# A change to a kernel

A Trainium2 kernel in raw Bass for eight cores. Each change is traced through the code before it is run; then its result is given, and at the end why.

## The inputs

From the reference program:

~~~python
kernel_name = 'mk_macaron_d1_jaxref_r8_aea259'
_drawn_inputs = setup_inputs
def setup_inputs(seed: int=0):
    np.random.seed(seed)
    _w = jnp.asarray
    def _L0_attn_setup():
        import jax, jax.numpy as jnp
        import numpy as np
        NUM_HEADS = 16
        key = jax.random.key(seed)
        ks = jax.random.split(key, 11)
        B, S, D = (4, 128, 128)
        M = 128
        hd = D // NUM_HEADS
        s = 0.02
        return {'x': jax.random.normal(ks[0], (B, S, D), jnp.float32), 'Wq': jax.random.normal(ks[1], (D, D), jnp.float32) * s, 'bq': jax.random.normal(ks[2], (D,), jnp.float32) * s, 'Wk': jax.random.normal(ks[3], (D, D), jnp.float32) * s, 'bk': jax.random.normal(ks[4], (D,), jnp.float32) * s, 'Wv': jax.random.normal(ks[5], (D, D), jnp.float32) * s, 'bv': jax.random.normal(ks[6], (D,), jnp.float32) * s, 'Wo': jax.random.normal(ks[7], (D, D), jnp.float32) * s, 'bo': jax.random.normal(ks[8], (D,), jnp.float32) * s, 'rel_k': jax.random.normal(ks[9], (2 * M + 1, hd), jnp.float32), 'rel_v': jax.random.normal(ks[10], (2 * M + 1, hd), jnp.float32)}
    _L0_attn_in = _L0_attn_setup()
    def _L0_ffn_setup():
        import jax, jax.numpy as jnp
        import numpy as np
        HIDDEN = 128
        INTER = 512
        key = jax.random.key(seed)
        k1, k2, k3, k4, k5 = jax.random.split(key, 5)
        hidden_states = jax.random.normal(k1, (4, 256, HIDDEN), dtype=jnp.float32)
        W1 = jax.random.normal(k2, (HIDDEN, INTER), dtype=jnp.float32) * (1.0 / np.sqrt(HIDDEN))
        b1 = jax.random.normal(k3, (INTER,), dtype=jnp.float32) * 0.02
        W2 = jax.random.normal(k4, (INTER, HIDDEN), dtype=jnp.float32) * (1.0 / np.sqrt(INTER))
        b2 = jax.random.normal(k5, (HIDDEN,), dtype=jnp.float32) * 0.02
        return {'hidden_states': hidden_states, 'W1': W1, 'b1': b1, 'W2': W2, 'b2': b2}
    _L0_ffn_in = _L0_ffn_setup()
    _d = {'L0_attn_x': _L0_attn_in['x'], 'L0_attn_Wq': _L0_attn_in['Wq'], 'L0_attn_bq': _L0_attn_in['bq'], 'L0_attn_Wk': _L0_attn_in['Wk'], 'L0_attn_bk': _L0_attn_in['bk'], 'L0_attn_Wv': _L0_attn_in['Wv'], 'L0_attn_bv': _L0_attn_in['bv'], 'L0_attn_Wo': _L0_attn_in['Wo'], 'L0_attn_bo': _L0_attn_in['bo'], 'L0_attn_rel_k': _L0_attn_in['rel_k'], 'L0_attn_rel_v': _L0_attn_in['rel_v'], 'L0_ffn_W1': _L0_ffn_in['W1'], 'L0_ffn_b1': _L0_ffn_in['b1'], 'L0_ffn_W2': _L0_ffn_in['W2'], 'L0_ffn_b2': _L0_ffn_in['b2']}
    _x0 = _d['L0_attn_x']
    _d['L0_attn_x'] = jax.random.normal(jax.random.fold_in(jax.random.key(seed), 1), (8, 512, 128), dtype=_x0.dtype)
    del _x0
    return _d
def setup_inputs(seed=0):
    import zlib
    import numpy as np
    out = dict(_drawn_inputs(seed))
    spreads = {}
    factors = {'L0_attn_Wq': 6.465,
     'L0_attn_bq': 8.0,
     'L0_attn_Wk': 8.0,
     'L0_attn_bk': 8.0,
     'L0_attn_Wv': 7.096,
     'L0_attn_bv': 8.0,
     'L0_attn_bo': 3.181,
     'L0_attn_rel_k': 5.117,
     'L0_ffn_b1': 5.104,
     'L0_ffn_b2': 3.433}
    for name, (base, spread) in spreads.items():
        noise = np.random.default_rng([zlib.crc32(name.encode()), seed]).standard_normal(out[name].shape)
        drawn = base * np.exp(spread * noise) if base else spread * noise
        out[name] = jnp.asarray(drawn.astype(out[name].dtype))
    for name, factor in factors.items():
        out[name] = (out[name] * factor).astype(out[name].dtype)
    return out
~~~

## The kernel

This version passes the check below. Parts that the changes do not touch are left out, as marked.

~~~python
from contextlib import ExitStack
import numpy as np
import concourse.bass as bass
from concourse import mybir
F32 = mybir.dt.float32
BF16 = mybir.dt.bfloat16
ALU = mybir.AluOpType
ACT = mybir.ActivationFunctionType
AX = mybir.AxisListType.X
CORES = 8
P = 128
S, D = 512, 128
H, HD = 16, 8
INTER = 512
REL = 128
NC = S // P
UQ = 32
UPG = P // UQ
UNITS = S // UQ
COLS = H * UQ
HALF_S = S // 2
EPS = 1e-5
SCALE = float(HD) ** -0.5
PAIRS = [(0, 0), (0, 1), (0, 2), (1, 0), (1, 1), (1, 2), (2, 0), (2, 1)]
PARTS = 3
NP = len(PAIRS)
Q_ROWS = [slice(0, 3), slice(3, 6), slice(6, 8)]
HALF = NP * HD
TR0, TRW = 512, 1024
NEARW = 2 * REL + 1
TV0 = 2 * P - 1
TVW = 3 * P
QUAD = 4
TILES = P // (QUAD * HD)
ROWQ = QUAD * TILES
SUM_ROW = 3 * HD
W_BUFS = 3
FOLD, TOP, EXP, USE = 1, 2, 4, 5
TURNS = UNITS + USE + 2 * UPG
WARM_START, WARM_NORM, WARM_SPLIT, WARM_STACK, WARM_VALUES, WARM_END = 12, (7, 3), 10, 8, 3, (5, 8, 2, 2)
def seat(h):
    return (h // 3, h % 3, 0) if h < 12 else (h - 12, 0, 1)
BY_QUADRANT = sorted(range(H), key=lambda h: (seat(h)[2], seat(h)[1], seat(h)[0]))
# ... lines 44 to 62 left out
def stack_constants():
    p, r = np.arange(P)[:, None], np.arange(P)[None, :]
    i, head, hp, pair = p // 32, (p % 32) // HD, r // HALF, np.array(PAIRS)[r % NP]
    same_d = p % HD == (r % HALF) // NP
    mats = [same_d & (head == 2 * al + hp) & (pair[:, :, operand] == i) for operand in (1, 0) for al in range(2)]
    mats += [same_d & (head == beta) & (pair[:, :, 0] == i) for beta in range(4)]
    return np.ascontiguousarray(np.concatenate(mats, axis=1).astype(np.float32))
CW = small_constants().shape[1]
C_PART, C_OWN = P, P + PARTS
C_SPREAD = C_OWN + 2 * QUAD
C_SEL = C_SPREAD + 4 * P
SEL_K, SEL_Q, SEL_R, SEL_N = 0, 2, 4, 8
def build(nc, x, wqT, wkT, wvT, woT, bq, bk, bv, bo, relk_rows, relv, w1, b1, w2, b2, cst, stk, out):
    with ExitStack() as ctx:
        def sb(name, shape, dt=F32):
            return ctx.enter_context(nc.sbuf_tensor(name, shape, dt))
        def ps(name, shape):
            return ctx.enter_context(nc.psum_tensor(name, shape, F32))
        def sem(name):
            return ctx.enter_context(nc.semaphore(name))
        stack_q = nc.dram_tensor("stack_q", (3, H, HD, NP, S), BF16).ap()
        relv_ext = nc.dram_tensor("relv_ext", (2 * TV0 + 1, HD), F32).ap()
        w1_sb = sb("w1_sb", [P, INTER])
        w2_sb = sb("w2_sb", [P, NC, D])
        wq_sb, wk_sb, wv_sb, wo_sb = (sb(n, [P, D]) for n in ("wq_sb", "wk_sb", "wv_sb", "wo_sb"))
        b1_sb = sb("b1_sb", [P, NC])
        bq_sb, bk_sb = sb("bq_sb", [P, 1]), sb("bk_sb", [P, 1])
        bv_sb, bo_sb, b2_sb = sb("bv_sb", [P, D]), sb("bo_sb", [P, D]), sb("b2_sb", [P, D])
        b2_half = sb("b2_half", [P, D])
        relv_far = sb("relv_far", [P, 2, HD])
        cst_sb = sb("cst_sb", [P, CW])
# ... lines 94 to 114 left out
        qh = sb("qh", [P, 2, H, P], BF16)
        qq = sb("qq", [P, 2, H, P], BF16)
# ... lines 117 to 128 left out
        hT = w[0][:, 3].rearrange("p (i m) t -> p i (m t)", m=NC)
        def room(buf, sizes):
            flat, at = w[buf][:].rearrange("p c h q -> p (c h q)"), np.cumsum([0] + sizes)
            return [flat[:, int(a):int(z)] for a, z in zip(at, at[1:])]
        x_in, xb, relk_f, relk_rest, relk_mix, relk_part, kp, k_rest, q_rest = room(
            1, [S, S, NEARW, NEARW, NEARW, NEARW, PARTS * S // 2, S, S])
        x_in, xb = (t.rearrange("p (c d) -> p c d", c=NC) for t in (x_in, xb))
        relk_part = relk_part.bitcast(BF16)[:, 0:NEARW]
        stk_f, qp, qe, qo, v_raw, v_sum = room(2, [SEL_N * P] + 3 * [PARTS * S // 2] + 2 * [S])
        v_raw, v_sum = (t.rearrange("p (c d) -> p c d", c=NC) for t in (v_raw, v_sum))
        kp, qp, qe, qo = (t.bitcast(BF16).rearrange("p (i s) -> p i s", i=PARTS) for t in (kp, qp, qe, qo))
        ps_s = ps("ps_s", [P, NC * COLS])
        ps_x = ps("ps_x", [P, 4 * 512])
        ps_m = ps_x[:, 0:512]
        ps_r = ps_x[:, 512:1024]
        def ps_o(G):
            return ps_x[:, 1024:1536] if G < NC - 1 else ps_s[:, 3 * COLS:4 * COLS]
        def post(G, i):
            if G == NC - 1:
                bank = (ps_s[:, 2 * COLS:3 * COLS], ps_s[:, 0:COLS], ps_s[:, COLS:2 * COLS], ps_m)[i]
                return bank[:, 0:P]
            return ps_x[:, 1536 + P * i:1536 + P * (i + 1)]
        x_loaded, up_loaded, down_loaded = sem("x_loaded"), sem("up_loaded"), sem("down_loaded")
        qkv_loaded, stk_loaded, relk_loaded = sem("qkv_loaded"), sem("stk_loaded"), sem("relk_loaded")
        ext_made, late_loaded, tv_loaded = sem("ext_made"), sem("late_loaded"), sem("tv_loaded")
        zeros_set, halves_set, zeroed, qeo_zeroed = sem("zeros_set"), sem("halves_set"), sem("zeroed"), sem("qeo_zeroed")
        ones_set, seats_set = sem("ones_set"), sem("seats_set")
        stats, var_made, rstds, xn_made = sem("stats"), sem("var_made"), sem("rstds"), sem("xn_made")
        transposed, xnT_made = sem("transposed"), sem("xnT_made")
        up_done, relu_act, relu_dve, down_done = sem("up_done"), sem("relu_act"), sem("relu_dve"), sem("down_done")
        half_made, xb_made, x1_made, x1_biased = sem("half_made"), sem("xb_made"), sem("x1_made"), sem("x1_biased")
        stk_cast = sem("stk_cast")
        k_done, q_done, v_done = sem("k_done"), sem("q_done"), sem("v_done")
        k_part, q_part = [[sem(f"{n}_part{i}") for i in range(PARTS)] for n in "kq"]
        k_left, q_left, lower_made = sem("k_left"), sem("q_left"), sem("lower_made")
        k_spread, q_spread = [[sem(f"{n}_spread{hf}") for hf in range(2)] for n in "kq"]
        even_odd = sem("even_odd")
        tr_step = sem("tr_step")
        stacked, stack_act, stack_dve = sem("stacked"), sem("stack_act"), sem("stack_dve")
# ... lines 168 to 177 left out
        compacted, rden_made, att_made = sem("compacted"), sem("rden_made"), sem("att_made")
        projected, x2_transposed = sem("projected"), sem("x2_transposed")
        x2_up_done, x2_down_done = sem("x2_up_done"), sem("x2_down_done")
        x2_made, x2_stats, x2_rstd, xn3_made = sem("x2_made"), sem("x2_stats"), sem("x2_rstd"), sem("xn3_made")
        x2_var, x2_biased = sem("x2_var"), sem("x2_biased")
        xn3T_made, h3_made, h3_last, fin_made = sem("xn3T_made"), sem("h3_made"), sem("h3_last"), sem("fin_made")
        out_stored = sem("out_stored")
        x_t = x.rearrange("(t p) d -> p t d", p=P)
        out_t = out.rearrange("(t p) d -> t p d", p=P)
        up_loads = [(cst_sb[:, 0:C_SPREAD], cst[:, 0:C_SPREAD]), (w1_sb[:], w1), (b1_sb[:], b1)]
        relk_loads = [(relk_f, relk_rows)]
        down_loads = [(w2_sb[:], w2.rearrange("(c p) d -> p c d", p=P)), (b2_sb[:], b2)]
        qkv_loads = [(wk_sb[:], wkT), (wq_sb[:], wqT), (bk_sb[:], bk), (bq_sb[:], bq), (wv_sb[:], wvT), (bv_sb[:], bv)]
        late_loads = [(cst_sb[:, C_SPREAD:CW], cst[:, C_SPREAD:CW]), (bo_sb[:], bo), (wo_sb[:], woT)]
        N_LATE = len(late_loads) + 2
        def at_least(e, s, n):
            if n > 0:
                e.wait_ge(s, n)
        def live(G):
            return 0 <= G < NC
        def unit(t, lag):
            return 0 <= t - lag < UNITS
        def stage(t):
            return divmod(t - USE, UPG)
        def lay_values(copy, n):
            src, dst = ((v_raw, v_pad), (v_sum, v_far))[n]
            for place in range(4):
                lo, hi, step = (place, 12, 3) if place < 3 else (12, H, 1)
                c0 = HD * (place % 3)
                copy(dst[:, :, lo:hi:step, c0:c0 + HD],
                     src.rearrange("p c (h d) -> p c h d", d=HD)[:, :, lo:hi:step, :]).then_inc(v_laid[n], 1)
        LAST_HALVES = [slice(NC // 2, NC), slice(0, NC // 2)]
        CHUNK_HALVES = [((0, 1), (2, 3))] * (NC - 1) + [((2, 3), (0, 1))]
        PAIR_A, PAIR_B, PAIR_C = ps_x[:, 0:1024], ps_x[:, 1024:2048], ps_s[:, 0:1024]
        BANK_PAIRS = [PAIR_A, PAIR_B, PAIR_C, PAIR_A, PAIR_B, PAIR_A, PAIR_B]
        BEFORE = {3: 0, 4: 1, 5: 3, 6: 4}
        def stack_round(n):
            if n == 0:
                return [(SEL_Q + a % 2, q3[0:PARTS * 32, a // 2, :]) for a in range(H // 2)], P
            if n < 3:
                return [(SEL_R + h % 4, q3[0:PARTS * 32, h // 4, :]) for h in range(8 * (n - 1), 8 * n)], P
            hf, lo = divmod(n - 3, 2)
            cols = slice(HALF_S * hf, HALF_S * (hf + 1))
            return [(SEL_K + a % 2, k3[0:PARTS * 32, a // 2, cols]) for a in range(4 * lo, 4 * lo + 4)], HALF_S
        def stack_out(n, share):
            rows, bank = slice(HALF * share, HALF * share + HALF), BANK_PAIRS[n]
            if n == 0:
                return (qh[rows, 0].rearrange("r (a hp) q -> r hp a q", hp=2)[:, share],
                        bank[rows].rearrange("r (a q) -> r a q", q=P))
            if n < 3:
                return (qq[rows, 0, 8 * (n - 1):8 * n].rearrange("r h (q two) -> r two h q", two=2)[:, share],
                        bank[rows].rearrange("r (h q two) -> r two h q", h=8, two=2)[:, share])
            hf, lo = divmod(n - 3, 2)
            return (k2[:, 4 * lo + 2 * share:4 * lo + 2 * share + 2, HALF_S * hf:HALF_S * (hf + 1)],
                    bank[:, 512 * share:512 * share + 512].rearrange("p (a s) -> p a s", a=2))
        Q_ROUNDS, ROUNDS = 3, 7
        def spread_rows(hf, n):
            parts3, cols = ((k3, slice(HALF_S * hf, HALF_S * (hf + 1))), (q3, slice(0, P)))[n]
            return [(parts3[:, b, cols], slice(32 * b, 32 * b + 32), cols) for b in range(4)]
        block = ctx.enter_context(nc.Block())
        @block.sync
        def _(sp):
            sp.dma_start(x_in, x_t).then_inc(x_loaded, 16)
            for loads, loaded in ((up_loads, up_loaded), (relk_loads, relk_loaded), (down_loads, down_loaded),
                                  ([(stk_f, stk)], stk_loaded), (qkv_loads, qkv_loaded), (late_loads, late_loaded)):
                for dst, src in loads:
                    sp.dma_start(dst, src).then_inc(loaded, 16)
            for n in range(2):
                sp.dma_start(relv_far[:, n, :],
                             bass.AP(relv.tensor, n * 2 * REL * HD, [[0, P], [1, HD]])).then_inc(late_loaded, 16)
            mid = TV0 - REL
            sp.dma_start(relv_ext[mid:mid + NEARW, :], relv).then_inc(ext_made, 16)
            sp.dma_start(relv_ext[0:mid, :], bass.AP(relv.tensor, 0, [[0, mid], [1, HD]])).then_inc(ext_made, 16)
            sp.dma_start(relv_ext[mid + NEARW:, :],
                         bass.AP(relv.tensor, 2 * REL * HD, [[0, mid], [1, HD]])).then_inc(ext_made, 16)
            sp.wait_ge(ext_made, 48)
            sp.dma_start(tv[:], bass.AP(relv_ext.tensor, 0, [[HD, P], [1, TVW * HD]])).then_inc(tv_loaded, 16)
            for i, pairs in enumerate(Q_ROWS):
                sp.wait_ge(even_odd, 2 * (i + 1))
                for n, src in enumerate((qp, qe, qo)):
                    sp.dma_start(stack_q[n].rearrange("h d c s -> (h d) c s")[:, pairs, P:S],
                                 src[:, i:i + 1, P:S].to_broadcast([P, len(range(NP)[pairs]), S - P])
                                 ).then_inc(q_stored, 16)
            sp.wait_ge(q_stored, 16 * 3 * PARTS)
            for g in range(1, NC):
                at_least(sp, scored, NC * UPG * (g - 1))
                q = slice(P * g, P * g + P)
                for hp in range(2):
                    rows = slice(HALF * hp, HALF * hp + HALF)
                    sp.dma_start(qh[rows, g % 2].rearrange("r (a hp) q -> r hp a q", hp=2)[:, hp],
                                 stack_q[0].rearrange("(a hp) d c s -> hp (d c) a s", hp=2)[hp][:, :, q]
                                 ).then_inc(q_ready[g], 16)
                    sp.dma_start(qq[rows, g % 2], stack_q[1 + hp].rearrange("h d c s -> (d c) h s")[:, :, q]
                                 ).then_inc(q_ready[g], 16)
            for G in range(NC):
                sp.wait_ge(fin_made, G + 1)
                sp.dma_start(out_t[G], out_sb[G][:]).then_inc(out_stored, 16)
            sp.wait_ge(out_stored, 16 * NC)
        @block.tensor
        def _(pe):
            def transpose_half(i, hf):
                for m in (2 * hf, 2 * hf + 1):
                    pe.wait_ge(xn_made, NC * i + m + 1)
                    mm = pe.transpose(ps_x[:, 512 * hf + P * (m % 2):512 * hf + P * (m % 2) + P], xn4[i][:, m, :], ident)
                mm.then_inc(transposed, 1)
            def warm(n, bank):
                for _ in range(n):
                    pe.matmul(bank, zeros[:, 0:P], zeros[:], start=True, stop=True)
            def stack(n):
                if n in BEFORE:
                    pe.wait_ge(stack_act, BEFORE[n] + 1)
                    at_least(pe, stack_dve, BEFORE[n] + 1 - Q_ROUNDS)
                mats, width = stack_round(n)
                for k, (mat, parts) in enumerate(mats):
                    mm = pe.matmul(BANK_PAIRS[n][:, width * k:width * (k + 1)], stk_bf[0:PARTS * 32, mat, :], parts,
                                   start=True, stop=True)
                mm.then_inc(stacked, 1)
            def scores(t, chunks):
                g, j = divmod(t, UPG)
                if j == 0 and g > 0 and 0 in chunks:
                    pe.wait_ge(q_ready[g], 64)
                for c in chunks:
# ... lines 300 to 313 left out
                    else:
                        j0 = TRW - P if c > g else 0
                        mm = pe.matmul(bank, tr[:, j0:j0 + P], qq[:, g % 2, :, UQ * j:UQ * j + UQ],
                                       start=False, stop=True, skip_group_check=True)
                    mm.then_inc(scored, 1)
            def turn(u):
                pe.wait_ge(maxed, u + 1)
                at_least(pe, max_copied, u)
                for b in range(UPG):
                    mm = pe.transpose(ps_m[:, P * b:P * b + P], mx[u % 2][:, P * b:P * b + P], ident)
                mm.then_inc(max_turned, 1)
            def spread_max(u):
                pe.wait_ge(top_made, u + 1)
                for b in range(UPG):
                    mm = pe.transpose(ps_m[:, P * b:P * b + P], top[u % 2][:, b:b + 1].to_broadcast([P, P]), ident)
                mm.then_inc(max_known, 1)
            def values(G, chunks):
                first, last = CHUNK_HALVES[G][0][0], CHUNK_HALVES[G][1][-1]
# ... lines 332 to 344 left out
                if last in chunks:
                    mm.then_inc(w_read, 1)
            def relative(u):
                G, j = divmod(u, UPG)
# ... lines 349 to 355 left out
                for op in range(UQ // ROWQ * j, UQ // ROWQ * (j + 1)):
                    for c in near:
                        for jj in range(TILES):
                            q0 = ROWQ * op + QUAD * jj
                            i0 = P * (c - G) - q0 + TV0 - (QUAD - 1)
                            mm = pe.matmul(ps_r[32 * jj:32 * jj + 32, H * QUAD * op:H * QUAD * (op + 1)],
                                           tv[:, HD * i0:HD * (i0 + QUAD)], w[G % W_BUFS][:, c, :, q0:q0 + QUAD],
                                           start=(c == near[0]), stop=(c == near[-1]))
                mm.then_inc(rel_done, 1)
            def select(G):
                pe.wait_ge(masked, 2 * (G + 1))
                for n in range(0, H, 4):
                    for pair in range(2):
                        for h in BY_QUADRANT[n:n + 4]:
                            quad, place, region = seat(h)
                            cols = ps_o(G)[32 * quad:32 * quad + 32, P * region:P * region + P]
                            mm = pe.matmul(cols.rearrange("p (o a r) -> p o a r", a=2, r=2 * QUAD)[:, :, pair],
                                           sel[:, pair, place, :], rown[:, h].rearrange("p (o r) -> p o r", r=2 * QUAD),
                                           start=False, stop=(region == 1 and pair == 1), skip_group_check=True)
                mm.then_inc(o_done, 1)
            def compact(G):
                pe.wait_ge(o_copied, G + 1)
                if G < NC - 1:
                    at_least(pe, fin_made, G)
                for n, rows in enumerate((spread, gather)):
                    for region in range(2):
                        mm = pe.matmul(post(G, n), rows[:, region, :], o_sb[:, region, :],
                                       start=(region == 0), stop=(region == 1))
                    mm.then_inc(compacted, 1)
            def project(G):
                pe.wait_ge(att_made, G + 1)
                pe.matmul(post(G, 0), attT[:], wo_sb[:], start=True, stop=True).then_inc(projected, 1)
            def transpose_x2(G):
                pe.wait_ge(xn3_made, G + 1)
                pe.transpose(post(G, 0), xn3[:], ident).then_inc(x2_transposed, 1)
            def up(G):
                pe.wait_ge(xn3T_made, G + 1)
                for i in range(NC):
                    mm = pe.matmul(post(G, i), w1_sb[:, P * i:P * i + P], xn3T[:], start=True, stop=True)
                    if i == NC - 1 or G == NC - 1:
                        mm.then_inc(x2_up_done, 1)
            def down(G):
                if G < NC - 1:
                    pe.wait_ge(h3_made, G + 1)
                for i in range(NC):
                    if G == NC - 1:
                        pe.wait_ge((h3_made, h3_last)[i % 2], (G + 1, 1)[i % 2] + i // 2)
                    mm = pe.matmul(post(G, 0), h3T[G % 2][:, i, :], w2_sb[:, i, :], start=(i == 0), stop=(i == NC - 1))
                mm.then_inc(x2_down_done, 1)
            pe.wait_ge(zeros_set, 1)
            warm(WARM_START, ps_s[:, 0:S])
            pe.wait_ge(up_loaded, 16 * len(up_loads))
            for hf in range(2):
                transpose_half(0, hf)
            for hf in range(2):
                pe.wait_ge(xnT_made, hf + 1)
                for i in range(NC):
                    mm = pe.matmul(ps_s[:, HALF_S * (NC * hf + i):HALF_S * (NC * hf + i + 1)], w1_sb[:, P * i:P * i + P],
                                   xnT[0][:, HALF_S * hf:HALF_S * (hf + 1)], start=True, stop=True)
                    if i % 2 == 1:
                        mm.then_inc(up_done, 1)
            pe.wait_ge(down_loaded, 16 * len(down_loads))
            for hf in range(2):
                pe.wait_ge(relu_act, hf + 1)
                pe.wait_ge(relu_dve, hf + 1)
                for m in (2 * hf, 2 * hf + 1):
                    for i in range(NC):
                        mm = pe.matmul(ps_x[:, 512 * (2 + hf) + P * (m % 2):512 * (2 + hf) + P * (m % 2) + P],
                                       hT[:, i, P * m:P * m + P], w2_sb[:, i, :], start=(i == 0), stop=(i == NC - 1))
                mm.then_inc(down_done, 1)
            pe.wait_ge(qkv_loaded, 16 * len(qkv_loads))
            for hf in range(2):
                warm(WARM_NORM[hf], ps_s[:, 2 * S * hf:2 * S * hf + S])
                transpose_half(1, hf)
                pe.wait_ge(xnT_made, 2 + hf + 1)
                k_first = [(0, wk_sb, k_done), (1, wq_sb, q_done)]
                for n, wt, done in (k_first[::-1], k_first)[hf]:
                    pe.matmul(ps_s[:, S * (2 * hf + n):S * (2 * hf + n) + HALF_S], wt[:],
                              xnT[1][:, HALF_S * hf:HALF_S * (hf + 1)], start=True, stop=True).then_inc(done, 1)
            pe.wait_ge(stk_cast, 1)
            pe.wait_ge(x1_made, 2)
# ... lines 437 to 446 left out
            for c in range(NC):
                mm = pe.matmul(ps_s[:, 3 * S + P * c:3 * S + P * c + P], xnT[1][:, P * c:P * c + P], wv_sb[:],
                               start=True, stop=True)
            mm.then_inc(v_done, 1)
            warm(WARM_VALUES, ps_s[:, 2 * S:3 * S])
            pe.wait_ge(k_spread[1], 4 * PARTS)
# ... lines 453 to 502 left out
        def _(act):
            def copy_half(i, hf):
                act.wait_ge(transposed, 2 * i + hf + 1)
                act.copy(xnT[i][:, HALF_S * hf:HALF_S * (hf + 1)], ps_x[:, 512 * hf:512 * hf + HALF_S]).then_inc(xnT_made, 1)
            def evacuate(t, pair):
                g, j = divmod(t, UPG)
                if j == 0 and pair == 0:
                    at_least(act, w_read, g - W_BUFS + 1)
                    if g == 2:
                        act.wait_ge(q_stored, 16 * 3 * PARTS)
                act.wait_ge(scored, NC * t + 2 * pair + 2)
                dst = w[g % W_BUFS][:, 2 * pair:2 * pair + 2, :, UQ * j:UQ * j + UQ].rearrange("p c h q -> p (c h) q")
                src = ps_s[:, 2 * COLS * pair:2 * COLS * (pair + 1)].rearrange("p (a q) -> p a q", q=UQ)
                act.copy(dst, src).then_inc(evacuated, 1)
            def exponent(u, chunks=slice(0, NC)):
                g, j = divmod(u, UPG)
                second = int(chunks == LAST_HALVES[1])
                act.wait_ge(shifted, u + 1 + second)
                v = w[g % W_BUFS][:, chunks, :, UQ * j:UQ * j + UQ].rearrange("p c h q -> p (c h) q")
                act.activation(v, v, ACT.Exp, scale=SCALE).then_inc(exped, 1)
            def copy_max(u):
                act.wait_ge(max_known, u + 1)
                at_least(act, shifted, u - 1)
                act.copy(mb[u % 2][:], ps_m).then_inc(max_copied, 1)
            def copy_o(G):
                act.wait_ge(o_done, G + 1)
                act.copy(o_sb[:].rearrange("p r q -> p (r q)"), ps_o(G)[:, 0:2 * P]).then_inc(o_copied, 1)
            def copy_x2(G):
                act.wait_ge(x2_transposed, G + 1)
                act.copy(xn3T[:], post(G, 0)).then_inc(xn3T_made, 1)
            def relu(G):
                act.wait_ge(x2_up_done, G + 1)
                for i in range(NC):
                    ins = act.activation(h3T[G % 2][:, i, :], post(G, i), ACT.Relu, bias=b1_sb[:, i:i + 1])
                ins.then_inc(h3_made, 1)
            def relu_last():
                for i in (0, 2):
                    act.wait_ge(x2_up_done, NC + i)
                    act.activation(h3T[(NC - 1) % 2][:, i, :], post(NC - 1, i), ACT.Relu,
                                   bias=b1_sb[:, i:i + 1]).then_inc(h3_made, 1)
            for hf in range(2):
                copy_half(0, hf)
            for hf in range(2):
                act.wait_ge(up_done, 2 * hf + 1)
                for i in range(2):
                    ins = act.activation(hT[:, i, HALF_S * hf:HALF_S * (hf + 1)],
                                         ps_s[:, HALF_S * (NC * hf + i):HALF_S * (NC * hf + i + 1)], ACT.Relu,
                                         bias=b1_sb[:, i:i + 1])
                ins.then_inc(relu_act, 1)
            act.wait_ge(stk_loaded, 16)
            act.copy(stk_bf[:].rearrange("p n r -> p (n r)"), stk_f).then_inc(stk_cast, 1)
            act.wait_ge(tr_step, 8)
            for n in range(2):
                rows, a, z = slice(HALF * n, HALF * n + HALF), TR0 - REL + n, TR0 + REL + n
                act.copy(tr[rows, 0:a], tr[rows, a:a + 1].to_broadcast([HALF, a])).then_inc(tr_step, 1)
                act.copy(tr[rows, z + 1:TRW], tr[rows, z:z + 1].to_broadcast([HALF, TRW - z - 1])).then_inc(tr_step, 1)
            def upper_part(hf, n):
                done, parts, bias, part_of = ((k_done, kp, bk_sb, k_part), (q_done, qp, bq_sb, q_part))[n]
                act.wait_ge(done, hf + 1)
                act.activation(parts[:, 0, HALF_S * hf:HALF_S * (hf + 1)],
                               ps_s[:, S * (2 * hf + n):S * (2 * hf + n) + HALF_S], ACT.Identity,
                               bias=bias[:, 0:1]).then_inc(part_of[0], 1)
            def middle_part(hf, n):
                rest, parts, k_or_q_left, part_of = ((k_rest, kp, k_left, k_part), (q_rest, qp, q_left, q_part))[n]
                cols = slice(HALF_S * hf, HALF_S * (hf + 1))
                act.wait_ge(k_or_q_left, hf + 1)
                act.copy(parts[:, 1, cols], rest[:, cols]).then_inc(part_of[1], 1)
            act.wait_ge(qkv_loaded, 16 * len(qkv_loads))
            copy_half(1, 0)
            upper_part(0, 1)
# ... lines 573 to 579 left out
            middle_part(1, 1)
            act.wait_ge(zeroed, ZEROED)
            for n in range(ROUNDS):
                act.wait_ge(stacked, n + 1)
# ... lines 584 to 616 left out
        def _(dve):
            def moments(i, src, chunks):
                lo, hi = chunks[0], chunks[-1] + 1
                n0 = 2 * NC * i + 2 * lo
                for m in chunks:
                    dve.bn_stats(st4[:, m, :], src[:, m, :]).then_inc(stats, 1)
                for k, m in enumerate(chunks):
                    dve.wait_ge(stats, n0 + k + 1)
                    dve.bn_aggr(mv4[:, m, :], st4[:, m, :]).then_inc(stats, 1)
                dve.wait_ge(stats, n0 + 2 * len(chunks))
                dve.tensor_scalar(var4[:, lo:hi], mv4[:, lo:hi, 1], EPS, None, ALU.add).then_inc(var_made, 1)
            def normalise(i, src, chunks):
                dve.wait_ge(rstds, 1 if i == 0 else 2 + chunks[0] // 2)
                for m in chunks:
                    dve.tensor_scalar(xn4[i][:, m, :], src[:, m, :], mv4[:, m, 0:1], rstd4[:, m:m + 1],
                                      ALU.subtract, ALU.mult).then_inc(xn_made, 1)
            def first_residual(hf):
                dve.wait_ge(down_done, hf + 1)
                dve.wait_ge(xb_made, 1)
                dve.scalar_tensor_tensor(out=x1[:, 2 * hf:2 * hf + 2, :],
                                         in0=ps_x[:, 512 * (2 + hf):512 * (2 + hf) + HALF_S].rearrange("p (m d) -> p m d", m=2),
                                         scalar=0.5, in1=xb[:, 2 * hf:2 * hf + 2, :],
                                         op0=ALU.mult, op1=ALU.add).then_inc(x1_made, 1)
            def left(hf, n):
                part_of, bias, rest, parts, done = ((k_part, bk_sb, k_rest, kp, k_left), (q_part, bq_sb, q_rest, qp, q_left))[n]
                cols = slice(HALF_S * hf, HALF_S * (hf + 1))
                dve.wait_ge(part_of[0], hf + 1)
                dve.scalar_tensor_tensor(out=rest[:, cols], in0=ps_s[:, S * (2 * hf + n):S * (2 * hf + n) + HALF_S],
                                         scalar=bias[:, 0:1], in1=parts[:, 0, cols],
                                         op0=ALU.add, op1=ALU.subtract).then_inc(done, 1)
            lower_count = [0]
            def spread_part(hf, n, i):
                parts, part_of, spread_of = ((kp, k_part, k_spread), (qp, q_part, q_spread))[n]
                if i < 2:
                    dve.wait_ge(part_of[i], hf + 1)
                else:
                    dve.wait_ge(lower_made, lower_count[0])
                for dst, rows, some in spread_rows(hf, n):
                    dve.tensor_copy(dst[32 * i:32 * i + 32], parts[rows, i, some]).then_inc(spread_of[hf], 1)
            def lower_part(hf, n):
                part_of, rest, parts = ((k_part, k_rest, kp), (q_part, q_rest, qp))[n]
                cols = (slice(HALF_S * hf, HALF_S * (hf + 1)), slice(0, P))[n]
                dve.wait_ge(part_of[1], hf + 1)
                dve.tensor_tensor(parts[:, 2, cols], rest[:, cols], parts[:, 1, cols], ALU.subtract).then_inc(lower_made, 1)
                lower_count[0] += 1
            def relu_half(hf):
                dve.wait_ge(up_done, 2 * hf + 2)
                for i in (2, 3):
                    ins = dve.tensor_scalar(hT[:, i, HALF_S * hf:HALF_S * (hf + 1)],
                                            ps_s[:, HALF_S * (NC * hf + i):HALF_S * (NC * hf + i + 1)],
                                            b1_sb[:, i:i + 1], 0.0, ALU.add, ALU.max)
                ins.then_inc(relu_dve, 1)
            def mask(G, parities):
                dve.wait_ge(rel_done, UPG * (G + 1))
                at_least(dve, o_done, G)
                for parity in parities:
                    own_cols = rown[:].rearrange("p h (o j q) -> p h o j q", j=2, q=QUAD)[:, :, :, parity]
                    keep = own[:, parity, :].unsqueeze(1).unsqueeze(1).to_broadcast([P, H, P // ROWQ, QUAD])
                    dve.tensor_tensor(own_cols, ps_r.rearrange("p (o h q) -> p h o q", h=H, q=QUAD), keep,
                                      ALU.mult).then_inc(masked, 1)
            def pair_max(t):
                g, j = divmod(t, UPG)
                v = w[g % W_BUFS][:, :, :, UQ * j:UQ * j + UQ]
                at_least(dve, maxed, t)
                if t == 0:
                    for n in range(2):
                        dve.wait_ge(evacuated, n + 1)
                        dve.tensor_tensor(mtmp[:, n], v[:, 2 * n], v[:, 2 * n + 1], ALU.max).then_inc(mtmp_made, 1)
                else:
                    dve.wait_ge(evacuated, 2 * t + 2)
                    dve.tensor_tensor(mtmp[:].rearrange("p c h q -> p (c h) q"),
                                      v[:, 0:2].rearrange("p c h q -> p (c h) q"),
                                      v[:, 2:4].rearrange("p c h q -> p (c h) q"), ALU.max).then_inc(mtmp_made, 1)
            def unit_max(t):
                dve.wait_ge(mtmp_made, t + 2)
                at_least(dve, max_turned, t - 1)
                dve.tensor_tensor(mx[t % 2][:], mtmp[:, 0].rearrange("p h q -> p (h q)"),
                                  mtmp[:, 1].rearrange("p h q -> p (h q)"), ALU.max).then_inc(maxed, 1)
            def top_of(u):
                dve.wait_ge(max_turned, u + 1)
                at_least(dve, max_known, u - 1)
                dve.reduce_max(top[u % 2][:], ps_m.rearrange("p (b k) -> p b k", b=UPG), axis=AX).then_inc(top_made, 1)
            def shift(u, parts=(slice(0, NC),)):
                g, j = divmod(u, UPG)
                dve.wait_ge(max_copied, u + 1)
                for chunks in parts:
                    v = w[g % W_BUFS][:, chunks, :, UQ * j:UQ * j + UQ]
                    m = mb[u % 2][:].rearrange("p (h q) -> p h q", h=H).unsqueeze(1)
                    m = m.to_broadcast([P, chunks.stop - chunks.start, H, UQ])
                    dve.tensor_tensor(v, v, m, ALU.subtract).then_inc(shifted, 1)
            def invert_sums(G):
                dve.wait_ge(compacted, 2 * G + (1 if G == NC - 1 else 2))
                dve.reciprocal(rden[:], post(G, 0)).then_inc(rden_made, 1)
            def attention(G):
                dve.wait_ge(rden_made, G + 1)
                dve.wait_ge(compacted, 2 * G + 2)
                dve.tensor_tensor(attT[:], post(G, 1), rden[:], ALU.mult).then_inc(att_made, 1)
            def second_residual(G):
                dve.wait_ge(projected, G + 1)
                dve.wait_ge(x1_biased, 1)
                dve.tensor_tensor(x2[G][:], post(G, 0), x1[:, G, :], ALU.add).then_inc(x2_made, 1)
            def second_moments(G):
                dve.wait_ge(x2_made, G + 1)
                dve.bn_stats(st[:], x2[G][:]).then_inc(x2_stats, 1)
                dve.wait_ge(x2_stats, 2 * G + 1)
                dve.bn_aggr(mv[:], st[:]).then_inc(x2_stats, 1)
                dve.wait_ge(x2_stats, 2 * G + 2)
                dve.tensor_scalar(var[:], mv[:, 1:2], EPS, None, ALU.add).then_inc(x2_var, 1)
            def second_norm(G):
                dve.wait_ge(x2_rstd, G + 1)
                at_least(dve, x2_transposed, G)
                dve.tensor_scalar(xn3[:], x2[G][:], mv[:, 0:1], rstd[:, 0:1],
                                  ALU.subtract, ALU.mult).then_inc(xn3_made, 1)
            def finish(G):
                dve.wait_ge(x2_down_done, G + 1)
                dve.wait_ge(x2_biased, G + 1)
                dve.scalar_tensor_tensor(out=out_sb[G][:], in0=post(G, 0), scalar=0.5, in1=x2[G][:],
                                         op0=ALU.mult, op1=ALU.add).then_inc(fin_made, 1)
            dve.memset(zeros[:], 0.0).then_inc(zeros_set, 1)
            dve.wait_ge(x_loaded, 16)
            moments(0, x_in, range(NC))
            normalise(0, x_in, range(NC))
            dve.wait_ge(down_loaded, 16 * len(down_loads))
            dve.tensor_scalar(b2_half[:], b2_sb[:], 0.5, None, ALU.mult).then_inc(half_made, 1)
            dve.wait_ge(up_loaded, 16 * len(up_loads))
            dve.wait_ge(relk_loaded, 16)
            dve.tensor_copy(relk_part, relk_f).then_inc(tr_step, 1)
            dve.wait_ge(tr_step, 1)
            dve.tensor_tensor(relk_rest, relk_f, relk_part, ALU.subtract).then_inc(tr_step, 1)
            dve.tensor_scalar(relk_mix, relk_part, part[:, 0:1], None, ALU.mult).then_inc(tr_step, 1)
            dve.wait_ge(tr_step, 3)
            dve.tensor_copy(relk_part, relk_rest).then_inc(tr_step, 1)
            dve.wait_ge(tr_step, 4)
            dve.tensor_tensor(relk_rest, relk_rest, relk_part, ALU.subtract).then_inc(tr_step, 1)
            dve.scalar_tensor_tensor(out=relk_mix, in0=relk_part, scalar=part[:, 1:2], in1=relk_mix,
                                     op0=ALU.mult, op1=ALU.add).then_inc(tr_step, 1)
            dve.wait_ge(tr_step, 6)
            for n in range(2):
                rows, j0 = slice(HALF * n, HALF * n + HALF), TR0 - REL + n
                dve.scalar_tensor_tensor(out=tr[rows, j0:j0 + NEARW], in0=relk_rest[rows], scalar=part[rows, 2:3],
                                         in1=relk_mix[rows], op0=ALU.mult, op1=ALU.add).then_inc(tr_step, 1)
            relu_half(0)
            relu_half(1)
            first_residual(0)
            dve.wait_ge(x1_made, 1)
            moments(1, x1, range(0, 2))
            first_residual(1)
            normalise(1, x1, range(0, 2))
            dve.wait_ge(x1_made, 2)
            moments(1, x1, range(2, 4))
            normalise(1, x1, range(2, 4))
            dve.wait_ge(qkv_loaded, 16 * len(qkv_loads))
            left(0, 1)
            left(0, 0)
# ... lines 771 to 781 left out
            for n in range(Q_ROUNDS, ROUNDS):
                dve.wait_ge(stacked, n + 1)
                dve.tensor_copy(*stack_out(n, 1)).then_inc(stack_dve, 1)
                if n == Q_ROUNDS + 1:
                    dve.wait_ge(v_done, 1)
                    dve.tensor_tensor(v_raw, ps_s[:, 3 * S:4 * S].rearrange("p (c d) -> p c d", c=NC),
                                      bv_sb[:].unsqueeze(1).to_broadcast([P, NC, D]), ALU.add).then_inc(v_made, 1)
            dve.wait_ge(late_loaded, 16 * N_LATE)
            dve.wait_ge(v_made, 1)
            for n in range(2):
                dve.tensor_tensor(v_sum[:, 2 * n:2 * n + 2, :].rearrange("p c (h d) -> p (c h) d", d=HD),
                                  v_raw[:, 2 * n:2 * n + 2, :].rearrange("p c (h d) -> p (c h) d", d=HD),
                                  relv_far[:, n, :].unsqueeze(1).to_broadcast([P, 2 * H, HD]), ALU.add).then_inc(v_sums, 1)
            dve.wait_ge(seats_set, 1)
            lay_values(dve.tensor_copy, 0)
            def relu_rest():
                for i in (1, 3):
                    dve.wait_ge(x2_up_done, NC + i)
                    dve.tensor_scalar(h3T[(NC - 1) % 2][:, i, :], post(NC - 1, i), b1_sb[:, i:i + 1], 0.0, ALU.add,
                                      ALU.max).then_inc(h3_last, 1)
            for t in range(TURNS):
                R, j = stage(t)
# ... lines 804 to 825 left out
        def _(pool):
            def root(norm, lo, hi):
                pool.wait_ge(var_made, norm)
                pool.tensor_tensor(rstd4[:, lo:hi], var4[:, lo:hi], minus_half[:, lo:hi], ALU.pow).then_inc(rstds, 1)
            pool.memset(minus_half[:], -0.5).then_inc(halves_set, 1)
            pool.memset(v_pad[:], 0.0).then_inc(ones_set, 1)
            pool.memset(v_far[:], 0.0).then_inc(ones_set, 1)
            pool.wait_ge(halves_set, 1)
            root(1, 0, NC)
            pool.wait_ge(xn_made, NC)
            pool.memset(qh[:, 0].rearrange("p h q -> p (h q)").bitcast(F32), 0.0).then_inc(zeroed, 1)
            pool.memset(qh[:, 1].rearrange("p h q -> p (h q)").bitcast(F32), 0.0).then_inc(zeroed, 1)
            pool.memset(qq[:, 0].rearrange("p h q -> p (h q)").bitcast(F32), 0.0).then_inc(zeroed, 1)
            pool.wait_ge(ones_set, 2)
            for dst in (v_pad, v_far):
                for place in range(4):
                    lo, hi, step = (place, 12, 3) if place < 3 else (12, H, 1)
                    c1 = SUM_ROW + place % 3
                    ins = pool.memset(dst[:, :, lo:hi:step, c1:c1 + 1], 1.0)
            ins.then_inc(seats_set, 1)
            pool.wait_ge(half_made, 1)
            pool.wait_ge(x_loaded, 16)
            pool.tensor_tensor(xb, x_in, b2_half[:].unsqueeze(1).to_broadcast([P, NC, D]),
                               ALU.add).then_inc(xb_made, 1)
            for hf in range(2):
                root(2 + hf, 2 * hf, 2 * hf + 2)
            for dst in (qe, qo):
                pool.memset(dst.rearrange("p i s -> p (i s)").bitcast(F32), 0.0).then_inc(qeo_zeroed, 1)
            pool.wait_ge(late_loaded, 16 * N_LATE)
            pool.wait_ge(xn_made, 2 * NC)
            pool.tensor_tensor(x1[:], x1[:], bo_sb[:].unsqueeze(1).to_broadcast([P, NC, D]),
                               ALU.add).then_inc(x1_biased, 1)
            pool.wait_ge(qeo_zeroed, 2)
            for i in range(PARTS):
                if i == 2:
                    pool.tensor_tensor(qp[:, 2, P:S], q_rest[:, P:S], qp[:, 1, P:S], ALU.subtract).then_inc(q_part[2], 1)
                pool.wait_ge(q_part[i], (2, 2, 1)[i])
                for n, dst in enumerate((qe, qo)):
                    pool.tensor_copy(dst[:, i, P:S].rearrange("p (s two) -> p s two", two=2)[:, :, n],
                                     qp[:, i, P:S].rearrange("p (s two) -> p s two", two=2)[:, :, n]).then_inc(even_odd, 1)
            def root_x2(G):
                pool.wait_ge(x2_var, G + 1)
                pool.tensor_tensor(rstd[:], var[:], minus_half[:, 0:1], ALU.pow).then_inc(x2_rstd, 1)
            def bias_x2(G):
                pool.wait_ge(xn3_made, G + 1)
                pool.tensor_tensor(x2[G][:], x2[G][:], b2_half[:], ALU.add).then_inc(x2_biased, 1)
            for G in range(NC):
                root_x2(G)
                bias_x2(G)
TR_STEPS = 12
ZEROED = 3
def kernel(**inputs):
# ... lines 878 to 880 left out
    def rows(v):
        return np.broadcast_to(v, (P, v.shape[0]))
# ... lines 883 to 893 left out
    args = [nc.dram_tensor(k, v.shape, mybir.dt.from_np(v.dtype), kind="ExternalInput").ap()
            for k, v in maps[0].items()]
    out = nc.dram_tensor("out", (S, D), F32, kind="ExternalOutput").ap()
# ... lines 897 to 900 left out
~~~

## The check

Each version is built for the chip and then run in the instruction-level simulator with its race detector on. The run must end, and the outputs must be finite and agree with the reference within bounds. A version can fail by a data race, a semaphore race, a deadlock, NaN or inf, wrong values, a read of memory that it has not written, or a refusal by the build. The simulator fills memory that was never written with NaN and refuses most reads of bytes that still belong to an earlier tile.

## Change 1, to the kernel above

~~~diff
--- before.py
+++ after.py
@@ -148,14 +148,14 @@
                 bank = (ps_s[:, 2 * COLS:3 * COLS], ps_s[:, 0:COLS], ps_s[:, COLS:2 * COLS], ps_m)[i]
                 return bank[:, 0:P]
             return ps_x[:, 1536 + P * i:1536 + P * (i + 1)]
-        x_loaded, up_loaded, down_loaded = sem("x_loaded"), sem("up_loaded"), sem("down_loaded")
+        x_loaded, cst_loaded, up_loaded, down_loaded = sem("x_loaded"), sem("cst_loaded"), sem("up_loaded"), sem("down_loaded")
         qkv_loaded, stk_loaded, relk_loaded = sem("qkv_loaded"), sem("stk_loaded"), sem("relk_loaded")
         ext_made, late_loaded, tv_loaded = sem("ext_made"), sem("late_loaded"), sem("tv_loaded")
         zeros_set, halves_set, zeroed, qeo_zeroed = sem("zeros_set"), sem("halves_set"), sem("zeroed"), sem("qeo_zeroed")
         ones_set, seats_set = sem("ones_set"), sem("seats_set")
         stats, var_made, rstds, xn_made = sem("stats"), sem("var_made"), sem("rstds"), sem("xn_made")
         transposed, xnT_made = sem("transposed"), sem("xnT_made")
-        up_done, relu_act, relu_dve, down_done = sem("up_done"), sem("relu_act"), sem("relu_dve"), sem("down_done")
+        up_done, relu_done, down_done = sem("up_done"), sem("relu_done"), sem("down_done")
         half_made, xb_made, x1_made, x1_biased = sem("half_made"), sem("xb_made"), sem("x1_made"), sem("x1_biased")
         stk_cast = sem("stk_cast")
         k_done, q_done, v_done = sem("k_done"), sem("q_done"), sem("v_done")
@@ -184,7 +184,8 @@
         out_stored = sem("out_stored")
         x_t = x.rearrange("(t p) d -> p t d", p=P)
         out_t = out.rearrange("(t p) d -> t p d", p=P)
-        up_loads = [(cst_sb[:, 0:C_SPREAD], cst[:, 0:C_SPREAD]), (w1_sb[:], w1), (b1_sb[:], b1)]
+        cst_loads = [(cst_sb[:, 0:C_SPREAD], cst[:, 0:C_SPREAD])]
+        up_loads = [(w1_sb[:], w1), (b1_sb[:], b1)]
         relk_loads = [(relk_f, relk_rows)]
         down_loads = [(w2_sb[:], w2.rearrange("(c p) d -> p c d", p=P)), (b2_sb[:], b2)]
         qkv_loads = [(wk_sb[:], wkT), (wq_sb[:], wqT), (bk_sb[:], bk), (bq_sb[:], bq), (wv_sb[:], wvT), (bv_sb[:], bv)]
@@ -238,7 +239,7 @@
         @block.sync
         def _(sp):
             sp.dma_start(x_in, x_t).then_inc(x_loaded, 16)
-            for loads, loaded in ((up_loads, up_loaded), (relk_loads, relk_loaded), (down_loads, down_loaded),
+            for loads, loaded in ((cst_loads, cst_loaded), (up_loads, up_loaded), (relk_loads, relk_loaded), (down_loads, down_loaded),
                                   ([(stk_f, stk)], stk_loaded), (qkv_loads, qkv_loaded), (late_loads, late_loaded)):
                 for dst, src in loads:
                     sp.dma_start(dst, src).then_inc(loaded, 16)
@@ -404,20 +405,19 @@
                 mm.then_inc(x2_down_done, 1)
             pe.wait_ge(zeros_set, 1)
             warm(WARM_START, ps_s[:, 0:S])
-            pe.wait_ge(up_loaded, 16 * len(up_loads))
+            pe.wait_ge(cst_loaded, 16)
             for hf in range(2):
                 transpose_half(0, hf)
+            pe.wait_ge(up_loaded, 16 * len(up_loads))
             for hf in range(2):
                 pe.wait_ge(xnT_made, hf + 1)
                 for i in range(NC):
                     mm = pe.matmul(ps_s[:, HALF_S * (NC * hf + i):HALF_S * (NC * hf + i + 1)], w1_sb[:, P * i:P * i + P],
                                    xnT[0][:, HALF_S * hf:HALF_S * (hf + 1)], start=True, stop=True)
-                    if i % 2 == 1:
-                        mm.then_inc(up_done, 1)
+                    mm.then_inc(up_done, 1)
             pe.wait_ge(down_loaded, 16 * len(down_loads))
             for hf in range(2):
-                pe.wait_ge(relu_act, hf + 1)
-                pe.wait_ge(relu_dve, hf + 1)
+                pe.wait_ge(relu_done, hf + 1)
                 for m in (2 * hf, 2 * hf + 1):
                     for i in range(NC):
                         mm = pe.matmul(ps_x[:, 512 * (2 + hf) + P * (m % 2):512 * (2 + hf) + P * (m % 2) + P],
@@ -543,12 +543,12 @@
             for hf in range(2):
                 copy_half(0, hf)
             for hf in range(2):
-                act.wait_ge(up_done, 2 * hf + 1)
-                for i in range(2):
+                for i in range(NC):
+                    act.wait_ge(up_done, NC * hf + i + 1)
                     ins = act.activation(hT[:, i, HALF_S * hf:HALF_S * (hf + 1)],
                                          ps_s[:, HALF_S * (NC * hf + i):HALF_S * (NC * hf + i + 1)], ACT.Relu,
                                          bias=b1_sb[:, i:i + 1])
-                ins.then_inc(relu_act, 1)
+                ins.then_inc(relu_done, 1)
             act.wait_ge(stk_loaded, 16)
             act.copy(stk_bf[:].rearrange("p n r -> p (n r)"), stk_f).then_inc(stk_cast, 1)
             act.wait_ge(tr_step, 8)
@@ -659,13 +659,6 @@
                 dve.wait_ge(part_of[1], hf + 1)
                 dve.tensor_tensor(parts[:, 2, cols], rest[:, cols], parts[:, 1, cols], ALU.subtract).then_inc(lower_made, 1)
                 lower_count[0] += 1
-            def relu_half(hf):
-                dve.wait_ge(up_done, 2 * hf + 2)
-                for i in (2, 3):
-                    ins = dve.tensor_scalar(hT[:, i, HALF_S * hf:HALF_S * (hf + 1)],
-                                            ps_s[:, HALF_S * (NC * hf + i):HALF_S * (NC * hf + i + 1)],
-                                            b1_sb[:, i:i + 1], 0.0, ALU.add, ALU.max)
-                ins.then_inc(relu_dve, 1)
             def mask(G, parities):
                 dve.wait_ge(rel_done, UPG * (G + 1))
                 at_least(dve, o_done, G)
@@ -733,12 +726,12 @@
                 dve.scalar_tensor_tensor(out=out_sb[G][:], in0=post(G, 0), scalar=0.5, in1=x2[G][:],
                                          op0=ALU.mult, op1=ALU.add).then_inc(fin_made, 1)
             dve.memset(zeros[:], 0.0).then_inc(zeros_set, 1)
+            dve.memset(qh[:, 0].rearrange("p h q -> p (h q)").bitcast(F32), 0.0).then_inc(zeroed, 1)
+            dve.memset(qq[:, 0].rearrange("p h q -> p (h q)").bitcast(F32), 0.0).then_inc(zeroed, 1)
             dve.wait_ge(x_loaded, 16)
             moments(0, x_in, range(NC))
             normalise(0, x_in, range(NC))
-            dve.wait_ge(down_loaded, 16 * len(down_loads))
-            dve.tensor_scalar(b2_half[:], b2_sb[:], 0.5, None, ALU.mult).then_inc(half_made, 1)
-            dve.wait_ge(up_loaded, 16 * len(up_loads))
+            dve.wait_ge(cst_loaded, 16)
             dve.wait_ge(relk_loaded, 16)
             dve.tensor_copy(relk_part, relk_f).then_inc(tr_step, 1)
             dve.wait_ge(tr_step, 1)
@@ -755,8 +748,6 @@
                 rows, j0 = slice(HALF * n, HALF * n + HALF), TR0 - REL + n
                 dve.scalar_tensor_tensor(out=tr[rows, j0:j0 + NEARW], in0=relk_rest[rows], scalar=part[rows, 2:3],
                                          in1=relk_mix[rows], op0=ALU.mult, op1=ALU.add).then_inc(tr_step, 1)
-            relu_half(0)
-            relu_half(1)
             first_residual(0)
             dve.wait_ge(x1_made, 1)
             moments(1, x1, range(0, 2))
@@ -833,9 +824,15 @@
             pool.wait_ge(halves_set, 1)
             root(1, 0, NC)
             pool.wait_ge(xn_made, NC)
-            pool.memset(qh[:, 0].rearrange("p h q -> p (h q)").bitcast(F32), 0.0).then_inc(zeroed, 1)
             pool.memset(qh[:, 1].rearrange("p h q -> p (h q)").bitcast(F32), 0.0).then_inc(zeroed, 1)
-            pool.memset(qq[:, 0].rearrange("p h q -> p (h q)").bitcast(F32), 0.0).then_inc(zeroed, 1)
+            pool.wait_ge(down_loaded, 16 * len(down_loads))
+            pool.tensor_scalar(b2_half[:], b2_sb[:], 0.5, None, ALU.mult).then_inc(half_made, 1)
+            pool.wait_ge(half_made, 1)
+            pool.wait_ge(x_loaded, 16)
+            pool.tensor_tensor(xb, x_in, b2_half[:].unsqueeze(1).to_broadcast([P, NC, D]),
+                               ALU.add).then_inc(xb_made, 1)
+            for hf in range(2):
+                root(2 + hf, 2 * hf, 2 * hf + 2)
             pool.wait_ge(ones_set, 2)
             for dst in (v_pad, v_far):
                 for place in range(4):
@@ -843,12 +840,6 @@
                     c1 = SUM_ROW + place % 3
                     ins = pool.memset(dst[:, :, lo:hi:step, c1:c1 + 1], 1.0)
             ins.then_inc(seats_set, 1)
-            pool.wait_ge(half_made, 1)
-            pool.wait_ge(x_loaded, 16)
-            pool.tensor_tensor(xb, x_in, b2_half[:].unsqueeze(1).to_broadcast([P, NC, D]),
-                               ALU.add).then_inc(xb_made, 1)
-            for hf in range(2):
-                root(2 + hf, 2 * hf, 2 * hf + 2)
             for dst in (qe, qo):
                 pool.memset(dst.rearrange("p i s -> p (i s)").bitcast(F32), 0.0).then_inc(qeo_zeroed, 1)
             pool.wait_ge(late_loaded, 16 * N_LATE)
~~~

### Trace

1. The hunks, in order.
 - `cst_loaded` is added; `relu_act` and `relu_dve` merge into `relu_done`.
 - `up_loads` loses the `cst` load, which becomes `cst_loads`.
 - The sync queue issues `cst_loads` first, onto `cst_loaded`.
 - PE waits `cst_loaded` before the first transposes and `up_loaded` after them. `up_done` is incremented after each of the four up matmuls of a half. The down matmuls wait on `relu_done`.
 - ACT does all four relus of a half, each behind its own `up_done` count.
 - `relu_half` is removed from DVE.
 - DVE gains memsets of `qh[:, 0]` and `qq[:, 0]`. It loses the `down_loaded` wait, `b2_half` and the `up_loaded` wait, and gains a `cst_loaded` wait.
 - DVE loses the two `relu_half` calls.
 - Pool loses those two memsets, gains `b2_half`, and does `xb` and the two `root` calls before the seat memsets.

2. Loads. `cst_loaded` receives one DMA, 16 in all, and both waits ask for 16. `ident` and `part` presumably lie in `cst_sb[:, 0:C_SPREAD]`, since `C_PART` is P; their definitions are left out. `up_loaded` now totals 32 and `16 * len(up_loads)` is 32. PE reads `w1_sb` only after that wait. Each semaphore is awaited only at its full total, so partial DMA increments cannot mislead a wait.

3. `b1_sb` on ACT. The early relus read `b1_sb[:, i:i + 1]` with no `up_loaded` wait on ACT. They wait on `up_done`, which comes from a PE matmul behind `pe.wait_ge(up_loaded, 16 * len(up_loads))`. That chain covers the bias load. DVE's later read in `relu_rest` is behind `x2_up_done`, also from PE after the same wait.

4. `up_done` counts. For hf=0, PE increments at i=0,1,2,3, reaching 1,2,3,4. For hf=1 it reaches 5 to 8. ACT waits `NC * hf + i + 1`: 1,2,3,4, then 5,6,7,8. PE is the sole incrementer and MATMULs complete in program order, so each count identifies one matmul. Its value is therefore sound. Which other bytes are in flight at that moment?

5. PSUM banks of the up matmuls. The output is `ps_s[:, HALF_S * (NC * hf + i):HALF_S * (NC * hf + i + 1)]` with HALF_S = 256 fp32 columns. A bank holds 512.
 - hf=0: i=0 has columns 0:256 and i=1 has 256:512, both bank 0. i=2 has 512:768 and i=3 has 768:1024, both bank 1.
 - hf=1: i=0 and 1 share bank 2; i=2 and 3 share bank 3.
 
 Before the change, the increment came only under `if i % 2 == 1`, after a bank's last write. ACT waited `2 * hf + 1` and DVE waited `2 * hf + 2`, so each reader got a finished bank.

6. The same place now. ACT waits `up_done` >= 1 and reads columns 0:256 of bank 0 on all 128 partitions. PE has just finished i=0 and goes directly to i=1, writing columns 256:512 of bank 0 on all 128 partitions. Is there any wait between them? Inside `for i in range(NC)`, PE has none; its only wait is `pe.wait_ge(xnT_made, hf + 1)` at the start of the half. ACT's wait of 1 does not include i=1. So the ACT read and the PE write are unordered on one bank and all four quadrants. The Trainium skill's PSUM page says that two engines on the same bank and quadrant collide even at disjoint columns, with no arbitration by the hardware.

7. Could incidental timing keep them apart? ACT has `copy_half(0, 1)` ahead of its relus, and PE starts hf=0 once `xnT_made` is 1, so the start of the ACT relu may slip. No semaphore makes it slip past i=1. The pattern recurs at i=2 against i=3 (wait 3, bank 1), hf=1 i=0 against i=1 (wait 5, bank 2), and i=2 against i=3 (wait 7, bank 3). For hf=1, ACT may be behind after doing four relus, but again nothing orders it. There are four unordered pairs.

8. How the rest of the kernel treats this. `up(G)` increments `x2_up_done` per matmul only for `G == NC - 1`, where `post` gives four different banks; otherwise only after i=3. `invert_sums` waits `2 * G + 2` while `post(G, 0)` and `post(G, 1)` share a bank, and `2 * G + 1` only for the last G. `stack_out` splits rounds 0 to 2 by 64 rows, hence by quadrants, and later rounds by banks. The printed code orders by bank throughout, and the change departs from that.

9. `relu_done`. ACT increments after i=3 of each half, to 1 then 2. PE waits `hf + 1`. ACT's queue is strict FIFO and all four `hT` writes are ACT's, so the increment follows them. The later `warm` and k/q matmuls on `ps_s` sit behind `relu_done` 2 on PE.

10. `zeroed`. DVE gives two increments and Pool one, total 3 = `ZEROED`; ACT's printed wait is for 3, the full total, so order among them is irrelevant. The regions `qh[:, 0]`, `qq[:, 0]` (DVE) and `qh[:, 1]` (Pool) are disjoint. Other consumers may be in left-out lines; no inference is made from those.

11. Pool. `tensor_scalar` on `b2_sb` into `b2_half` is SBUF to SBUF, behind `down_loaded` 32, and `half_made` is awaited before `xb`. `b2_half` has no DVE reader in the printed lines. `root(2, 0, 2)` waits `var_made` 2, which needs DVE's `first_residual(0)`. That needs `xb_made`, now issued just before on Pool. `normalise(1, ...)` waits `rstds` 2, then 3, each supplied by a root. `seats_set` is needed only at `dve.wait_ge(seats_set, 1)`, much later, so no cycle appears.

12. DVE's removed waits. Nothing printed between the memsets and `first_residual` reads `b1_sb` or `b2_sb`. The rel-k steps keep `relk_loaded` and their `tr_step` chain. `first_residual` waits `down_done` and `xb_made`; its banks are ps_x 2 and 3, one per half, each complete at its `down_done` count.

13. Weighing. Loads, counts, the moved Pool work and the zeroing hold on the printed lines. The per-matmul `up_done` leaves ACT reading a PSUM bank that PE may still be writing, first at hf=0, i=0 against i=1 in bank 0, early in the run and ahead of anything else suspect. The bytes are disjoint, so the values could come out right, but a check that counts bank conflicts as races should stop there. The forecast is a data race of the PSUM bank kind.

Verdict before the run: it fails with a data race (chance of passing: 6 in 100).

### Result

The version failed with a data race.

~~~text
PsumBankConflict: PSUM bank conflict (core 0): Activation READ(ps_s) and the earlier PE WRITE(ps_s) both use PSUM bank 0, partitions 0-31, and nothing orders them: the earlier instruction is PE instruction #18 and engine Activation is only synchronized with PE instructions through #17.
Prior Instruction I-139 :  PE Matmult out=[dt.float32@ps_s_set+256:[[2048, 128], [1, 256]]] in=[dt.float32@weights0_set+2048:[[8192, 128], [1, 256]], dt.float32@w1_sb_set+128:[[512, 128], [1, 128]]] start_tensor_calc=True stop_tensor_calc=True tile_size=(128, 128) tile_position=(0, 0)  update:S[up_done]++1
Current Instruction I-2499 : ACT Activation wait:S[up_done]>=1 out=[dt.float32@weights0_set+6144:[[8192, 128], [1, 256]]] in=[dt.float32@ps_s_set:[[2048, 128], [1, 256]], dt.float32@b1_sb_set:[[4, 128], [1, 1]], 1, 0] func=ActivationFunctionType.Relu 
~~~

## Trying a fix

Steps 5 and 6: the PE write at `ps_s_set+256`, PE #18, is i=1; the Activation read behind `up_done`>=1 is i=0, ordered only through #17. A repair can count both matmuls of each bank; rounding ACT's wait up mends all four pairs.

~~~diff
--- before.py
+++ after.py
@@ -545,5 +545,5 @@
             for hf in range(2):
                 for i in range(NC):
-                    act.wait_ge(up_done, NC * hf + i + 1)
+                    act.wait_ge(up_done, NC * hf + 2 * (i // 2) + 2)
                     ins = act.activation(hT[:, i, HALF_S * hf:HALF_S * (hf + 1)],
                                          ps_s[:, HALF_S * (NC * hf + i):HALF_S * (NC * hf + i + 1)], ACT.Relu,
~~~

ACT now waits for 2, 2, 4, 4 and then 6, 6, 8, 8, so PE has finished both writes of a bank before either relu reads it. The largest wait equals the eight increments, and PE reaches them without `relu_done`, so no cycle arises. What remains is a second fault behind this early stop: Pool's moved work, DVE's removed waits, or a left-out reader of `zeroed`. The printed lines show none. Chance of passing: 89 in 100.

The patched version passed the check.

The run confirms that waits of 2, 2, 4, 4 and then 6, 6, 8, 8 leave no conflict that the check finds; the patched version was not run on a chip. The patch cures the fault. It gives up the overlap of a bank's first relu with the second matmul into that bank, which was the fault itself. ACT's relus keep all four places per half, but the odd counts of `up_done` now release nothing.

## Why change 1 failed

The deciding rule is in the message and in the Trainium skill's PSUM page: two engines on one bank and quadrant must be ordered even at disjoint columns. Before the change, `if i % 2 == 1` protected these lines, since `up_done` rose only after a bank's second matmul. The page says that the chip does not arbitrate: overlapping accesses raise `PSUM_COLLISION`, and colliding reads mostly return wrong data. On a chip the first relus could therefore read wrong values (not run).

The trace in hindsight. The forecast was right, and steps 5 and 6 decided it. The recounted numbers hold: `up_done` waits 1 to 8, four unordered pairs, `ZEROED` 3, two `up_loads` for a total of 32. One side remark is too strong. Step 1 says that the sync queue issues `cst_loads` first, but `sp.dma_start(x_in, x_t)` is issued before them. It does not bear on the verdict. Step 2 guesses where `ident` and `part` lie ("presumably"), their definitions being left out; step 10 leaves unseen consumers aside. The pass of the patched version, which keeps the split loads, the moved Pool work and the DVE memsets, settles those doubts for the simulator.

To carry over. When a change makes a semaphore count finer, from once per PSUM bank to once per matmul, check whether any later matmul that nothing orders after the released read writes the same bank in the same 32-partition quadrants; disjoint columns do not separate them, while different quadrants or banks do.
